# A change to a kernel

A Trainium2 kernel in raw Bass. Each change is traced through the code before it is run; then its result is given, and at the end why.

## The inputs

The reference program's inputs, by name, type and shape:

~~~text
x: float32 [16, 256, 256]
ctx_1024: float32 [16, 256, 256]
g_xattn: float32 [1]
g_ffn: float32 [1]
L0_xattn_W_kv: float32 [512, 256]
L0_xattn_b_kv: float32 [512]
L0_xattn_W_out: float32 [256, 256]
L0_xattn_b_out: float32 [256]
L0_ffn_gate_w: float32 [8, 256]
L0_ffn_w1: float32 [8, 256, 1024]
L0_ffn_w2: float32 [8, 1024, 256]
~~~

## The kernel

This version passes the check below. Parts that the changes do not touch are left out, as marked.

~~~python
from contextlib import ExitStack
import concourse.bass as bass
from concourse import mybir
def flamingo_gated_block_kernel(nc, x, ctx_in, g_xattn, g_ffn, W_kv, b_kv, W_out, b_out, gate_w, w1, w2, out):
    fp32 = mybir.dt.float32
    bf16 = mybir.dt.bfloat16
    f32r = mybir.dt.float32r
    u32 = mybir.dt.uint32
    ALU = mybir.AluOpType
    ACT = mybir.ActivationFunctionType
    AX = mybir.AxisListType
    B, T, D = x.shape
    E, _, F = w1.shape
    P = 128
    H = 16
    DK = D // H
    CAP = 2 * T // E
    G = 4
    BG = B // G
    J = T // P
    TG = BG * J
    DC = D // P
    FC = F // P
    PR = BG // 2
    EARLY, LATE, ROUTING = (11, 11), (12, 13), (4, 12)
    HV, HP = max(LATE), H - min(ROUTING)
    EPS = 1e-5
    Q = 4
    FQ = F // Q
    NT = G * TG
    NE = G * E
    LAG = 3
    XB = 6
    N0 = E + LAG
    R0 = BG * E
    R2 = J * R0
    n1 = NT - N0 + 1
    gl = G - 1
    routing = lambda s: s % TG == 2 and s > TG
    heads = lambda t: ROUTING if routing(t) else LATE if t >= N0 - 1 else EARLY
    assert 2 * CAP == P and TG == E and BG == 4 and n1 == NE - E - 2
    x_t = x.rearrange("b (j p) c -> (b j) p c", p=P)
    c_t = ctx_in.rearrange("b (j p) c -> (b j) p c", p=P)
# ... lines 44 to 47 left out
    w1x_d = nc.dram_tensor("w1_parts", [E * Q, P, 2, DC, FQ], fp32).ap()
    xn_d = [nc.dram_tensor(f"xn_scratch{g}", [TG * P, D], fp32).ap() for g in range(G)]
    es = ExitStack()
    with es:
        def sb(name, shape, dt=fp32):
            return es.enter_context(nc.sbuf_tensor(name, shape, dt))
        def sb_overlaid(first, second):
            with nc.sbuf_tensor(*first) as one:
                pass
            return one, sb(*second)
        def sem(name):
            return es.enter_context(nc.semaphore(name))
        def sems(name, k):
            return [sem(f"{name}{i}") for i in range(k)]
        ident = sb("ident", [P, P])
        minus_ident = sb("minus_ident", [P, P], f32r)
        ones_b = sb("ones_b", [3, P], bf16)
        neg_half = sb("neg_half", [P, 2])
# ... lines 66 to 72 left out
        xt = sb("xt", [P, XB, D])
# ... lines 74 to 86 left out
        S = sb("S", [P, H * DK])
        Sc = sb("Sc", [P, H * DK])
# ... lines 89 to 93 left out
        x2 = sb("x2", [P, 2, D])
        x_junk = sb("x_junk", [P, D])
        x_sum = sb("x_sum", [P, 1])
        x_mean = sb("x_mean", [P, 2])
        x_square = sb("x_square", [P, 1])
        x_shift = sb("x_shift", [P, 1])
        eps = sb("eps", [P, 1])
# ... lines 101 to 103 left out
        x2_mean = sb("x2_mean", [P, 2])
        x2_shift = sb("x2_shift", [P, 1])
        ve = sb("ve", [P, 2])
        rs = sb("rs", [P, 2])
        xn = sb("xn", [P, 2, D])
        xnT = sb("xnT", [P, DC, P])
        lg = sb("lg", [P, J, BG, E])
# ... lines 111 to 120 left out
        earlier = sb("earlier", [R0, CAP])
# ... lines 122 to 129 left out
        w1in, w1s = sb_overlaid(("w1in", [P, Q, 2, DC, FQ], fp32), ("w1s", [P, Q, 2, DC, FQ], f32r))
        w2l, w2s = sb_overlaid(("w2l", [P, 2, FC, D], f32r), ("w2s", [P, 2, FC, D], fp32))
        w1raw = sb("w1raw", [P, 2, Q, DC, FQ])
        w2h = sb("w2h", [P, FC, D], f32r)
        hp0 = sb("hp0", [P, FC, BG * CAP], f32r)
        hh = [hp0[:, :, :], hp1[:, 0:FC * BG * CAP].rearrange("p (f n) -> p f n", f=FC)]
        ys = sb("ys", [P, 2, PR, D])
        bank = [es.enter_context(nc.psum_tensor(f"bank{i}", [P, 512], fp32)) for i in range(8)]
        KV, S0, S1, HB, YB, XT = bank[0:2], bank[2], bank[3], bank[4:6], bank[6], bank[7]
        LB = HB + [YB, XT]
        rest_loaded = sem("rest_loaded")
        setup_loaded, setup_b, gates_loaded, gates_tanh = sem("setup_loaded"), sem("setup_b"), sem("gates_loaded"), sem("gates_tanh")
        ident_ready, consts_ready, base_ready = sem("ident_ready"), sem("consts_ready"), sem("base_ready")
        setup_t, setup_ev = sem("setup_t"), sem("setup_ev")
        bias_rows, bias_step, bias_moved = sem("bias_rows"), sem("bias_step"), sem("bias_moved")
        grec_ready, eps_ready, ve_set, shift_ready = sem("grec_ready"), sem("eps_ready"), sem("ve_set"), sem("shift_ready")
        shift2_ready = sem("shift2_ready")
        x_loaded, c_loaded = sems("x_loaded", XB), sems("c_loaded", 2)
        ctT_psum, ctT_ready, kv_psum, kvs_ready = sem("ctT_psum"), sem("ctT_ready"), sem("kv_psum"), sem("kvs_ready")
        x_step, vex_ready, x2_step, ve_ready, rs_ready = (
            sem("x_step"), sem("vex_ready"), sem("x2_step"), sem("ve_ready"), sem("rs_ready"))
        q_ready, xn_ready = sem("q_ready"), sem("xn_ready")
        prodv_s, prodp_s, tree_s = sem("prodv_s"), sem("prodp_s"), sem("tree_s")
        Sv_done, Sp_done, mx_done, Sc_ready, E_ready, den_done, rden_done = (
            sem("Sv_done"), sem("Sp_done"), sem("mx_done"), sem("Sc_ready"), sem("E_ready"), sem("den_done"), sem("rden_done"))
        cov_done, cop_done, con_ready = sem("cov_done"), sem("cop_done"), sem("con_ready")
        coT_psum, coT_ready, wo_psum, x2_ready = sem("coT_psum"), sem("coT_ready"), sem("wo_psum"), sem("x2_ready")
# ... lines 157 to 168 left out
        raw_loaded, high_made, low_psum, low_made, parts_stored = (
            [sems("raw_even", Q), sems("raw_odd", Q)], sem("high_made"), sem("low_psum"), sem("low_made"), sems("parts_stored", Q))
# ... lines 171 to 175 left out
        def _(sp):
            def load_x(t):
                if t >= XB:
                    sp.wait_ge(x2_ready, t - XB + 1)
                sp.dma_start(xt[:, t % XB, :], x_t[t]).then_inc(x_loaded[t % XB], 16)
            def load_c(t):
                if t >= 2:
                    sp.wait_ge(ctT_psum, t - 1)
                sp.dma_start(ct[:, t % 2, :], c_t[t]).then_inc(c_loaded[t % 2], 16)
            def store_x2(t):
                sp.wait_ge(x2_ready, t + 1)
                sp.dma_start(o_t[t], x2[:, t % 2, :]).then_inc(x2_stored[t % 2], 16)
            def store_xn(t):
                sp.wait_ge(xn_ready, t + 1)
                sp.dma_start(xn_d[t // TG][P * (t % TG):P * (t % TG) + P, :], xn[:, t % 2, :]).then_inc(xn_stored[t % 2], 16)
            def load_w1(n, k):
                if n > 0:
                    sp.wait_ge(h_psum, Q * (n - 1) + k + 1)
                sp.dma_start(w1in[:, k], w1x_d[Q * (n % E) + k]).then_inc(w1_loaded[k], 16)
            def load_raw(e, k):
                if e > 1:
                    sp.wait_ge(low_psum, Q * (e - 2) + k + 1)
                sp.dma_start(w1raw[:, e % 2, k], w1_q[e, k]).then_inc(raw_loaded[e % 2][k], 16)
            def store_parts(e, k):
                sp.wait_ge(low_made, Q * e + k + 1)
                sp.dma_start(w1x_d[Q * e + k], w1s[:, k].bitcast(fp32)).then_inc(parts_stored[k], 16)
            def load_w2(n):
                if n >= 2:
                    sp.wait_ge(y_psum, 2 * (n - 1))
                sp.dma_start(w2s[:, n % 2, :, :], w2_d[n % E]).then_inc(w2_loaded[n % 2], 16)
# ... lines 206 to 228 left out
            for s in range(NT):
                n = s - N0
                if s + 3 < NT:
                    load_c(s + 3)
                if s == N0 - 1:
                    for k in range(Q):
                        sp.wait_ge(parts_stored[k], 16 * E)
                        load_w1(0, k)
                if 0 <= n and n + 1 < NE:
                    for k in range(2):
                        load_w1(n + 1, k)
                if s + 4 < NT:
                    load_x(s + 4)
                if s < E:
                    for k in range(2):
                        store_parts(s, k)
                        if s + 2 < E:
                            load_raw(s + 2, k)
                if 2 <= s <= NT + 1:
                    store_xn(s - 2)
                if s < E:
                    for k in range(2, Q):
                        store_parts(s, k)
                        if s + 2 < E:
                            load_raw(s + 2, k)
                if 0 <= n and n + 1 < NE:
                    for k in range(2, Q):
                        load_w1(n + 1, k)
# ... lines 257 to 277 left out
        def _(pool):
            def share(heads, in0, in1, dst, n_tree, done, root=None):
                full = [P, heads, DK, DK]
                in0, in1 = in0.unsqueeze(1).broadcast_to(full), in1.unsqueeze(2).broadcast_to(full)
                pv = prod_p[:, 0:heads * DK * DK].rearrange("p (h a b) -> p h a b", a=DK, b=DK)
                pool.tensor_tensor(pv, in0, in1, ALU.mult).then_inc(prodp_s, 1)
                if root is not None:
                    rsqrt(root)
                pool.wait_ge(prodp_s, n_tree + 1)
                src = prod_p[:, 0:heads * DK * DK].rearrange("p (r b) -> p r b", b=DK)
                for k, buf in enumerate((tree_a, tree_b, tree_c)):
                    w = DK >> (k + 1)
                    nxt = buf[:, 0:heads * DK * w].rearrange("p (r b) -> p r b", b=w)
                    pool.tensor_tensor(nxt, src[:, :, 0:w], src[:, :, w:2 * w], ALU.add).then_inc(tree_s, 1)
                    pool.wait_ge(tree_s, 3 * n_tree + k + 1)
                    src = nxt
                pool.tensor_tensor(dst.rearrange("p (r b) -> p r b", b=1), src[:, :, 0:1], src[:, :, 1:2], ALU.add).then_inc(done, 1)
            def rsqrt(n):
                if n < NT:
                    pool.wait_ge(vex_ready, n + 1)
                if n >= 3:
                    pool.wait_ge(ve_ready, n - 2)
                if n >= 1:
                    pool.wait_ge(q_ready, min(n, NT))
                if n >= 4:
                    pool.wait_ge(xn_ready, n - 3)
                pool.tensor_tensor(rs[:, :], ve[:, :], neg_half[:, :], ALU.pow).then_inc(rs_ready, 1)
            def scores(t):
                hk = heads(t)[0]
                qi = q[:, t % 2, :].rearrange("p (h d) -> p h d", d=DK)[:, hk:H, :]
                Kv = kvs[:, t % 2, 0:D].rearrange("p (t d) -> p t d", d=DK)
                pool.wait_ge(q_ready, t + 1)
                pool.wait_ge(kvs_ready, t + 1)
                if t > 0:
                    pool.wait_ge(Sc_ready, t)
                share(H - hk, Kv, qi, S[:, hk * DK:H * DK], 2 * t, Sp_done, t + 1 if routing(t) else None)
            def values(t):
                hc = heads(t)[1]
                Vv = kvs[:, t % 2, D:2 * D].rearrange("p (d t) -> p d t", t=DK)
                Ev = Ex[:, :].rearrange("p (h t) -> p h t", t=DK)[:, hc:H, :]
                pool.wait_ge(E_ready, t + 1)
                if t > 0:
                    pool.wait_ge(con_ready, t)
                share(H - hc, Vv, Ev, co[:, hc * DK:H * DK], 2 * t + 1, cop_done)
            def gather(n):
                g, e = n // E, n % E
                if e == 0:
                    pool.wait_ge(ids_ready, 2 * (g + 1))
                    for stored in xn_stored:
                        pool.wait_ge(stored, 16 * (TG // 2) * (g + 1))
                if n >= 2:
                    pool.wait_ge(xt_psum, n - 1)
                for p in range(PR):
                    pool.indirect_dma_start(out=xg[:, n % 2, p, :], out_offset=None, in_=xn_d[g][:, :],
                                            in_offset=bass.IndirectOffsetOnAxis(ap=ids[:, g % 2, p * E + e:p * E + e + 1], axis=0)
                                            ).then_inc(xg_loaded[n % 2][p], 16)
            def add_rows(n):
                g, e = n // E, n % E
                if e == 0:
                    for stored in x2_stored:
                        pool.wait_ge(stored, 16 * (TG // 2) * (g + 1))
                for p in range(PR):
                    pool.wait_ge(y_ready, 2 * n + p + 1)
                    if n > 0:
                        pool.wait_ge(added[p], 16 * n)
                    pool.indirect_dma_start(out=out_rows[:, :],
                                            out_offset=bass.IndirectOffsetOnAxis(ap=ids[:, g % 2, p * E + e:p * E + e + 1], axis=0),
                                            in_=ys[:, n % 2, p, :], in_offset=None, element_offset=g * TG * P * D,
                                            compute_op=ALU.add).then_inc(added[p], 16)
            def rows_in(s):
                m = s - E - 1
                if m >= 0 and m % E != 0 and m < NE:
                    gather(m)
            def first_rows_in(s):
                m = s - E - 2
                if m >= 0 and m % E == 0 and m < NE:
                    gather(m)
            def rows_out(s):
                if 0 <= s - N0 - 2 < NE:
                    add_rows(s - N0 - 2)
# ... lines 358 to 374 left out
            for s in range(NT):
                scores(s)
                if not routing(s):
                    rsqrt(s + 1)
                rows_out(s)
                first_rows_in(s)
                if not routing(s):
                    rows_in(s)
                values(s)
                if routing(s):
                    rows_in(s)
            rsqrt(NT + 1)
            gather(n1 + 1)
            rsqrt(NT + 2)
            add_rows(n1 - 3)
            add_rows(n1 - 2)
            gather(n1 + 2)
# ... lines 392 to 400 left out
        def _(dve):
            def wait_apart(sem, value):
                dve.wait_ge(sem, value)
                dve.memset(spare[:, :], 0.0)
            def products(heads, in0, in1, dst, n, done):
                full = [P, heads, DK, DK]
                in0, in1 = in0.unsqueeze(1).broadcast_to(full), in1.unsqueeze(2).broadcast_to(full)
                pv = prod_v[:, 0:heads * DK * DK].rearrange("p (h a b) -> p h a b", a=DK, b=DK)
                dve.tensor_tensor(pv, in0, in1, ALU.mult).then_inc(prodv_s, 1)
                dve.wait_ge(prodv_s, n + 1)
                dve.tensor_reduce(dst, prod_v[:, 0:heads * DK * DK].rearrange("p (r b) -> p r b", b=DK), axis=AX.X, op=ALU.add).then_inc(done, 1)
            def residual(t):
                dve.wait_ge(wo_psum, t + 1)
                if t >= 2:
                    dve.wait_ge(x2_stored[t % 2], 16 * (t // 2))
                dve.scalar_tensor_tensor(x2[:, t % 2, :], S0[:, 0:D], tanh_g[:, 0:1], xt[:, t % XB, :],
                                         ALU.mult, ALU.add).then_inc(x2_ready, 1)
            def tile(t):
                hk, hc = heads(t)
                kvp = KV[t % 2]
                row_max, row_rec = kvp[:, 0:H], kvp[:, H:2 * H]
                Kp = kvp[:, 0:D].rearrange("p (t d) -> p t d", d=DK)
                Vp = kvp[:, D:2 * D].rearrange("p (d t) -> p d t", t=DK)
                qi = q[:, t % 2, :].rearrange("p (h d) -> p h d", d=DK)[:, 0:hk, :]
                Ev = Ex[:, :].rearrange("p (h t) -> p h t", t=DK)
                dve.wait_ge(kvs_ready, t + 1)
                dve.wait_ge(q_ready, t + 1)
                products(hk, Kp, qi, S[:, 0:hk * DK], 2 * t, Sv_done)
                if routing(t):
                    choose_tokens(t // TG - 1)
                dve.wait_ge(Sp_done, t + 1)
                dve.wait_ge(Sv_done, t + 1)
                Sv = S[:, :].rearrange("p (h t) -> p h t", t=DK)
                dve.reduce_max(row_max, Sv, AX.X).then_inc(mx_done, 1)
                dve.wait_ge(mx_done, t + 1)
                if t > 0:
                    dve.wait_ge(E_ready, t)
                dve.tensor_tensor(Sc[:, :].rearrange("p (h t) -> p h t", t=DK), Sv,
                                  row_max.unsqueeze(2).broadcast_to([P, H, DK]), ALU.subtract).then_inc(Sc_ready, 1)
                if t > 0:
                    residual(t - 1)
                if routing(t):
# ... lines 443 to 462 left out
            def gate_start(g):
                dve.wait_ge(lg_ready, TG * (g + 1))
                dve.reduce_max(gmx, v8(lg), AX.X).then_inc(gstep, 1)
                dve.wait_ge(gstep, 3 * g + 1)
                dve.tensor_tensor(v8(lgs), v8(lg), bc(gmx), ALU.subtract).then_inc(gstep, 1)
# ... lines 468 to 474 left out
            def take_probs(g):
                dve.wait_ge(prT_psum, g + 1)
                dve.tensor_copy(work[:, :], XT[0:R2, 0:P]).then_inc(work_ready, 1)
                wait_apart(work_ready, g + 1)
                if g > 0:
                    dve.wait_ge(route_psum, g)
# ... lines 481 to 509 left out
            def choose_tokens(g):
                take_probs(g)
                top_rounds(g, range(CAP // 8))
                lists_out(g)
# ... lines 514 to 527 left out
            def low_tokens(n):
                dve.wait_ge(xh_ready, n + 1)
                dve.tensor_tensor(xin[:, n % 2, 1].rearrange("p c n -> p (c n)"), XT[:, :],
                                  xin[:, n % 2, 0].rearrange("p c n -> p (c n)").bitcast(fp32), ALU.subtract).then_inc(xin_ready, 1)
# ... lines 532 to 587 left out
        def _(act):
            def copy(dst, src, done):
                act.activation(dst, src, ACT.Copy).then_inc(done, 1)
            def take_ctT(t):
                act.wait_ge(ctT_psum, t + 1)
                copy(ctT[:, :, :].rearrange("p c t -> p (c t)"), S0[:, 0:D], ctT_ready)
            def take_kv(t):
                act.wait_ge(kv_psum, t + 1)
                if t >= 2:
                    act.wait_ge(cop_done, t - 1)
                copy(kvs[:, t % 2, :], KV[t % 2][:, :], kvs_ready)
            def exponentials(t):
                act.wait_ge(Sc_ready, t + 1)
                if t > 0:
                    act.wait_ge(cov_done, t)
                    act.wait_ge(cop_done, t)
                act.activation(Ex[:, :], Sc[:, :], ACT.Exp, scale=DK ** -0.5).then_inc(E_ready, 1)
            def take_coT(t):
                act.wait_ge(coT_psum, t + 1)
                copy(coT[:, :, :].rearrange("p c t -> p (c t)"), S1[:, 0:D], coT_ready)
            def x_stats(t):
                act.wait_ge(x_loaded[t % XB], 16 * (t // XB) + 16)
                act.activation(x_junk[:, :], xt[:, t % XB, :], ACT.Copy, accum_out=x_sum[:, :]).then_inc(x_step, 1)
                act.wait_ge(x_step, 3 * t + 1)
                act.activation(x_mean[:, t % 2:t % 2 + 1], x_sum[:, :], ACT.Copy, scale=-1.0 / D).then_inc(x_step, 1)
                act.wait_ge(x_step, 3 * t + 2)
                act.activation(x_junk[:, :], xt[:, t % XB, :], ACT.Square, bias=x_mean[:, t % 2:t % 2 + 1],
                               accum_out=x_square[:, :]).then_inc(x_step, 1)
                act.wait_ge(x_step, 3 * t + 3)
                if t > 0:
                    act.wait_ge(rs_ready, t)
                act.activation(ve[:, 0:1], x_square[:, :], ACT.Identity, bias=eps[:, :], scale=1.0 / D).then_inc(vex_ready, 1)
            def x2_stats(t):
                act.wait_ge(x2_ready, t + 1)
                act.activation(x_junk[:, :], x2[:, t % 2, :], ACT.Copy, accum_out=x2_sum[:, :]).then_inc(x2_step, 1)
                act.wait_ge(x2_step, 3 * t + 1)
                act.activation(x2_mean[:, t % 2:t % 2 + 1], x2_sum[:, :], ACT.Copy, scale=-1.0 / D).then_inc(x2_step, 1)
                act.wait_ge(x2_step, 3 * t + 2)
                act.activation(x_junk[:, :], x2[:, t % 2, :], ACT.Square, bias=x2_mean[:, t % 2:t % 2 + 1],
                               accum_out=x2_square[:, :]).then_inc(x2_step, 1)
                act.wait_ge(x2_step, 3 * t + 3)
                act.wait_ge(rs_ready, t + 3)
                act.activation(ve[:, 1:2], x2_square[:, :], ACT.Identity, bias=eps[:, :], scale=1.0 / D).then_inc(ve_ready, 1)
            def make_q(t):
                act.wait_ge(rs_ready, t + 1)
                act.activation(x_shift[:, :], x_mean[:, t % 2:t % 2 + 1], ACT.Copy, scale=rs[:, 0:1]).then_inc(shift_ready, 1)
                act.wait_ge(shift_ready, t + 1)
                if t >= 2:
                    act.wait_ge(Sv_done, t - 1)
                    act.wait_ge(Sp_done, t - 1)
                act.activation(q[:, t % 2, :], xt[:, t % XB, :], ACT.Identity, bias=x_shift[:, :], scale=rs[:, 0:1]).then_inc(q_ready, 1)
            def make_xn(t):
                act.wait_ge(rs_ready, t + 4)
                act.activation(x2_shift[:, :], x2_mean[:, t % 2:t % 2 + 1], ACT.Copy, scale=rs[:, 1:2]).then_inc(shift2_ready, 1)
                act.wait_ge(shift2_ready, t + 1)
                if t >= 2:
                    act.wait_ge(xnT_psum, t - 1)
                    act.wait_ge(xn_stored[t % 2], 16 * (t // 2))
                act.activation(xn[:, t % 2, :], x2[:, t % 2, :], ACT.Identity, bias=x2_shift[:, :], scale=rs[:, 1:2]).then_inc(xn_ready, 1)
            def take_xnT(t):
                act.wait_ge(xnT_psum, t + 1)
                copy(xnT[:, :, :].rearrange("p c t -> p (c t)"), S1[:, 0:D], xnT_ready)
            def take_logits(t):
                act.wait_ge(lg_psum, t + 1)
                i = t % TG
                copy(lg[:, i % J, i // J, :], S1[:, D:D + E], lg_ready)
            def gate_exp(g):
                act.wait_ge(gstep, 3 * g + 2)
                act.activation(pe_[:, :, :, :].rearrange("p j b e -> p (j b e)"),
                               lgs[:, :, :, :].rearrange("p j b e -> p (j b e)"), ACT.Exp).then_inc(gexp_ready, 1)
            def take_xh(n):
                act.wait_ge(xt_psum, n + 1)
                copy(xin[:, n % 2, 0].rearrange("p c n -> p (c n)"), XT[:, :], xh_ready)
            def gelu(n, k):
                act.wait_ge(h_psum, Q * n + k + 1)
                act.activation(hT[:, n % 2, 2 * k:2 * k + 2, :].rearrange("p f n -> p (f n)"), HB[k % 2][:, :], ACT.Gelu).then_inc(h_ready, 1)
# ... lines 664 to 673 left out
            def make_high(e, k):
                act.wait_ge(raw_loaded[e % 2][k], 16 * (e // 2 + 1))
                if e > 0:
                    act.wait_ge(parts_stored[k], 16 * e)
                copy(w1s[:, k, 0], w1raw[:, e % 2, k], high_made)
            def take_low(e, k):
                act.wait_ge(low_psum, Q * e + k + 1)
                copy(w1s[:, k, 1], LB[k][:, :].rearrange("p (c f) -> p c f", c=DC), low_made)
            for a in range(DC):
                rows = W_kv[2 * P * a:2 * P * (a + 1), :].rearrange("(n two) c -> two n c", two=2)
                for kv in range(2):
# ... lines 685 to 703 left out
            make_q(0)
            take_ctT(1)
            x_stats(1)
            for s in range(N0 - 1):
                if s > 0:
                    take_coT(s - 1)
                take_kv(s + 1)
                if s < E:
                    make_high(s, 0)
                    make_high(s, 1)
                exponentials(s)
                if s < E:
                    take_low(s, 0)
                    take_low(s, 1)
                make_q(s + 1)
                if s >= 2:
                    make_xn(s - 2)
                if s < E:
                    make_high(s, 2)
                    make_high(s, 3)
                x_stats(s + 2)
                if s >= 2:
                    take_xnT(s - 2)
                if s < E:
                    take_low(s, 2)
                    take_low(s, 3)
                if s >= 2:
                    take_logits(s - 2)
                if routing(s + 1):
                    gate_exp(s // TG - 1)
                take_ctT(s + 2)
                if s >= 1:
                    x2_stats(s - 1)
            for s in range(N0 - 1, NT):
                n = s - N0
                if routing(s):
# ... lines 740 to 743 left out
                    take_coT(s - 1)
                    take_kv(s + 1)
                    make_xn(s - 2)
                    x_stats(s + 2)
                    make_q(s + 1)
                    act.activation(exp_warm[:, :], tanh_g[:, 0:1], ACT.Exp)
                    take_xnT(s - 2)
# ... lines 751 to 768 left out
                exponentials(s)
                take_xh(n + 1)
                make_xn(s - 2)
                if s + 2 < NT:
                    x_stats(s + 2)
                if routing(s + 1):
                    make_q(s + 1)
                take_xnT(s - 2)
# ... lines 777 to 825 left out
        def _(pe):
            def transposes(dst, src, n):
                for c in range(n):
                    ins = pe.transpose(dst[:, P * c:P * (c + 1)], src[:, P * c:P * (c + 1)], ident[:, :])
                return ins
            def ctx_transposes(t):
                pe.wait_ge(c_loaded[t % 2], 16 * (t // 2) + 16)
                if 2 <= t <= N0:
                    pe.wait_ge(ctT_ready, t)
                    pe.wait_ge(x2_ready, t - 2)
                elif t > N0:
                    pe.wait_ge(x2_ready, t - 2)
                transposes(S0, ct[:, t % 2, :], DC).then_inc(ctT_psum, 1)
            def project_kv(t):
                pe.wait_ge(ctT_ready, t + 1)
                if t >= 2:
                    pe.wait_ge(cov_done, t - 1)
                for c in range(DC):
                    pe.matmul(KV[t % 2][:, :], ctT[:, c, :], wkvT[:, c, :], start=(c == 0), stop=False)
                if t == 0:
                    pe.wait_ge(bias_step, 5)
                    for k in range(3):
                        ins = pe.matmul(KV[0][:, :], ones_b[0:1, :], bias_pc[0:1, k, 0:2 * D], start=False, stop=(k == 2))
                    ins.then_inc(kv_psum, 1)
                    return
                if t == 1:
                    pe.wait_ge(bias_moved, 3 * 16)
                pe.matmul(KV[t % 2][:, :], ones_b[:, :], bias_b[:, 0:2 * D], start=False, stop=True).then_inc(kv_psum, 1)
            def co_transposes(t):
                pe.wait_ge(con_ready, t + 1)
                if t >= 2:
                    pe.wait_ge(lg_ready, t - 1)
                transposes(S1, con[:, :], DC).then_inc(coT_psum, 1)
            def project_out(t):
                pe.wait_ge(coT_ready, t + 1)
                for c in range(DC):
                    pe.matmul(S0[:, 0:D], coT[:, c, :], woT[:, c, :], start=(c == 0), stop=False)
                pe.matmul(S0[:, 0:D], ones_b[:, :], bias_b[:, 2 * D:3 * D], start=False, stop=True).then_inc(wo_psum, 1)
            def xn_transposes(t):
                pe.wait_ge(xn_ready, t + 1)
                if t == NT - 1:
                    pe.wait_ge(lg_ready, t)
                transposes(S1, xn[:, t % 2, :], DC).then_inc(xnT_psum, 1)
            def logits(t):
                pe.wait_ge(xnT_ready, t + 1)
                for c in range(DC):
                    ins = pe.matmul(S1[:, D:D + E], xnT[:, c, :], gwT[:, c, :], start=(c == 0), stop=(c == DC - 1))
                ins.then_inc(lg_psum, 1)
            def prob_transposes(g):
                pe.wait_ge(pr_ready, g + 1)
                pe.wait_ge(xin_ready, E * g if g < gl else n1 + 1)
                pe.transpose(XT[0:R2, 0:P], pr[:, :, :, :].rearrange("p j b e -> p (j b e)"), ident[:, :]).then_inc(prT_psum, 1)
            def route_columns(g):
                pe.wait_ge(lists_ready, 2 * (g + 1))
                pe.wait_ge(xin_ready, E * g)
                for v in range(2):
                    ins = pe.matmul(XT[:, T + R0 * v:T + R0 * (v + 1)], lists2[:, v].rearrange("r b s -> r (b s)"),
                                    ident[0:R0, 0:R0], start=True, stop=True)
                ins.then_inc(route_psum, 1)
# ... lines 885 to 896 left out
            def hidden(n, k):
                pe.wait_ge(w1_loaded[k], 16 * (n + 1))
                if k == 0:
                    pe.wait_ge(xin_ready, n + 1)
                if 4 * n + k >= 2:
                    pe.wait_ge(h_ready, 4 * n + k - 1)
                terms = [(c, w, x_) for c in range(DC) for w, x_ in ((0, 0), (0, 1), (1, 0))]
                for f in range(2):
                    for m, (c, w, x_) in enumerate(terms):
                        ins = pe.matmul(HB[k % 2][:, D * f:D * (f + 1)], w1in[:, k, w, c, P * f:P * (f + 1)].bitcast(f32r),
                                        xin[:, n % 2, x_, c, :], start=(m == 0), stop=(m == len(terms) - 1))
                ins.then_inc(h_psum, 1)
            def outputs(n, p):
# ... lines 910 to 921 left out
                for f in range(FC):
# ... lines 923 to 929 left out
                    ins = pe.matmul(dst, hl[:, n % 2, f, cols], w2h[:, f, :], start=False, stop=(f == FC - 1))
                ins.then_inc(y_psum, 1)
            def low_part(e, k):
                pe.wait_ge(high_made, Q * e + k + 1)
                if e > 0:
                    pe.wait_ge(low_made, Q * (e - 1) + k + 1)
                pe.matmul(LB[k][:, :], ident[:, :], w1raw[:, e % 2, k].rearrange("p c f -> p (c f)"), start=True, stop=False)
                pe.matmul(LB[k][:, :], minus_ident[:, :], w1s[:, k, 0].rearrange("p c f -> p (c f)"),
                          start=False, stop=True).then_inc(low_psum, 1)
            pe.wait_ge(ident_ready, 2)
            ctx_transposes(0)
            pe.wait_ge(setup_loaded, 4 * 16)
            for c in range(DC):
# ... lines 943 to 954 left out
            pe.wait_ge(setup_ev, 2 * DC)
            pe.wait_ge(minus_ready, 1)
            for s in range(N0 - 1):
                if s > 0:
                    co_transposes(s - 1)
                project_kv(s + 1)
                if s > 0:
                    project_out(s - 1)
                if s < E:
                    for k in range(2):
                        low_part(s, k)
                if s >= 2:
                    xn_transposes(s - 2)
                if s < E:
                    for k in range(2, Q):
                        low_part(s, k)
                if s >= 2:
                    logits(s - 2)
                ctx_transposes(s + 2)
            pe.wait_ge(low_made, Q * E)
            for s in range(N0 - 1, NT):
                n = s - N0
                if n >= 0 and s + 1 < NT:
                    ctx_transposes(s + 1)
                if routing(s):
                    prob_transposes(s // TG - 1)
                if n >= 0:
                    hidden(n, 0)
                    hidden(n, 1)
                co_transposes(s - 1)
# ... lines 985 to 1044 left out
_INS = ['x', 'ctx_1024', 'g_xattn', 'g_ffn', 'L0_xattn_W_kv', 'L0_xattn_b_kv', 'L0_xattn_W_out', 'L0_xattn_b_out',
        'L0_ffn_gate_w', 'L0_ffn_w1', 'L0_ffn_w2']
_OUTS = [((16, 256, 256), 'float32')]
def kernel(**inputs):
# ... lines 1049 to 1054 left out
    for name in _INS:
        a = _np.ascontiguousarray(inputs[name])
        arrays[f"in_{name}_dram"] = a
        args.append(nc.dram_tensor(f"in_{name}_dram", a.shape, _mybir.dt.from_np(a.dtype), kind="ExternalInput").ap())
    for i, (shape, dtype) in enumerate(_OUTS):
        dt = _mybir.dt.from_np(_np.dtype(dtype))
        args.append(nc.dram_tensor(f"out_{i}_dram", shape, dt, kind="ExternalOutput").ap())
# ... lines 1062 to 1066 left out
~~~

## The check

Each version is built for the chip and then run in the instruction-level simulator with its race detector on. The run must end, and the outputs must be finite and agree with the reference within bounds. A version can fail by a data race, a semaphore race, a deadlock, NaN or inf, wrong values, a read of memory that it has not written, or a refusal by the build. The simulator fills memory that was never written with NaN and refuses most reads of bytes that still belong to an earlier tile.

## Change 1, to the kernel above

~~~diff
--- before.py
+++ after.py
@@ -22,7 +22,8 @@
     DC = D // P
     FC = F // P
     PR = BG // 2
-    EARLY, LATE, ROUTING = (11, 11), (12, 13), (4, 12)
+    START, EARLY, LATE, FIRST_ROUTING, ROUTING = (11, 11), (12, 11), (12, 13), (9, 8), (4, 12)
+    HR = 8
     HV, HP = max(LATE), H - min(ROUTING)
     EPS = 1e-5
     Q = 4
@@ -37,7 +38,11 @@
     n1 = NT - N0 + 1
     gl = G - 1
     routing = lambda s: s % TG == 2 and s > TG
-    heads = lambda t: ROUTING if routing(t) else LATE if t >= N0 - 1 else EARLY
+    summed = lambda t: 0 < t < N0
+    heads = lambda t: (START if t == 0 else FIRST_ROUTING if t == N0 - 1 else EARLY if t < N0 - 1 else
+                       ROUTING if routing(t) else LATE)
+    Sc_count = lambda t: t + 1 + min(t, N0 - 1)
+    quarters = lambda s: [divmod(i, Q) for i in range(3 * s, min(3 * s + 3, Q * E))]
     assert 2 * CAP == P and TG == E and BG == 4 and n1 == NE - E - 2
     x_t = x.rearrange("b (j p) c -> (b j) p c", p=P)
     c_t = ctx_in.rearrange("b (j p) c -> (b j) p c", p=P)
@@ -94,7 +99,8 @@
         x2 = sb("x2", [P, 2, D])
         x_junk = sb("x_junk", [P, D])
         x_sum = sb("x_sum", [P, 1])
-        x_mean = sb("x_mean", [P, 2])
+        sum_max = sb("sum_max", [P, HR])
+        x_mean = sb("x_mean", [P, 4])
         x_square = sb("x_square", [P, 1])
         x_shift = sb("x_shift", [P, 1])
         eps = sb("eps", [P, 1])
@@ -104,7 +110,7 @@
         x2_mean = sb("x2_mean", [P, 2])
         x2_shift = sb("x2_shift", [P, 1])
         ve = sb("ve", [P, 2])
-        rs = sb("rs", [P, 2])
+        rs = sb("rs", [P, 2, 2])
         xn = sb("xn", [P, 2, D])
         xnT = sb("xnT", [P, DC, P])
         lg = sb("lg", [P, J, BG, E])
@@ -131,12 +137,13 @@
         w2l, w2s = sb_overlaid(("w2l", [P, 2, FC, D], f32r), ("w2s", [P, 2, FC, D], fp32))
         w1raw = sb("w1raw", [P, 2, Q, DC, FQ])
         w2h = sb("w2h", [P, FC, D], f32r)
-        hp0 = sb("hp0", [P, FC, BG * CAP], f32r)
+        hp0, prod_s = sb_overlaid(("hp0", [P, FC, BG * CAP], f32r), ("prod_s", [P, DK * HR * DK], fp32))
         hh = [hp0[:, :, :], hp1[:, 0:FC * BG * CAP].rearrange("p (f n) -> p f n", f=FC)]
         ys = sb("ys", [P, 2, PR, D])
         bank = [es.enter_context(nc.psum_tensor(f"bank{i}", [P, 512], fp32)) for i in range(8)]
         KV, S0, S1, HB, YB, XT = bank[0:2], bank[2], bank[3], bank[4:6], bank[6], bank[7]
-        LB = HB + [YB, XT]
+        LB = HB + [XT]
+        SP = YB[:, 0:HR * DK]
         rest_loaded = sem("rest_loaded")
         setup_loaded, setup_b, gates_loaded, gates_tanh = sem("setup_loaded"), sem("setup_b"), sem("gates_loaded"), sem("gates_tanh")
         ident_ready, consts_ready, base_ready = sem("ident_ready"), sem("consts_ready"), sem("base_ready")
@@ -150,6 +157,7 @@
             sem("x_step"), sem("vex_ready"), sem("x2_step"), sem("ve_ready"), sem("rs_ready"))
         q_ready, xn_ready = sem("q_ready"), sem("xn_ready")
         prodv_s, prodp_s, tree_s = sem("prodv_s"), sem("prodp_s"), sem("tree_s")
+        prods_ready, sums_psum = sem("prods_ready"), sem("sums_psum")
         Sv_done, Sp_done, mx_done, Sc_ready, E_ready, den_done, rden_done = (
             sem("Sv_done"), sem("Sp_done"), sem("mx_done"), sem("Sc_ready"), sem("E_ready"), sem("den_done"), sem("rden_done"))
         cov_done, cop_done, con_ready = sem("cov_done"), sem("cop_done"), sem("con_ready")
@@ -191,6 +199,8 @@
             def load_w1(n, k):
                 if n > 0:
                     sp.wait_ge(h_psum, Q * (n - 1) + k + 1)
+                if n < E:
+                    sp.wait_ge(parts_stored[k], 16 * (n + 1))
                 sp.dma_start(w1in[:, k], w1x_d[Q * (n % E) + k]).then_inc(w1_loaded[k], 16)
             def load_raw(e, k):
                 if e > 1:
@@ -232,25 +242,22 @@
                     load_c(s + 3)
                 if s == N0 - 1:
                     for k in range(Q):
-                        sp.wait_ge(parts_stored[k], 16 * E)
                         load_w1(0, k)
                 if 0 <= n and n + 1 < NE:
                     for k in range(2):
                         load_w1(n + 1, k)
                 if s + 4 < NT:
                     load_x(s + 4)
-                if s < E:
-                    for k in range(2):
-                        store_parts(s, k)
-                        if s + 2 < E:
-                            load_raw(s + 2, k)
+                for e, k in quarters(s)[0:1]:
+                    store_parts(e, k)
+                    if e + 2 < E:
+                        load_raw(e + 2, k)
                 if 2 <= s <= NT + 1:
                     store_xn(s - 2)
-                if s < E:
-                    for k in range(2, Q):
-                        store_parts(s, k)
-                        if s + 2 < E:
-                            load_raw(s + 2, k)
+                for e, k in quarters(s)[1:3]:
+                    store_parts(e, k)
+                    if e + 2 < E:
+                        load_raw(e + 2, k)
                 if 0 <= n and n + 1 < NE:
                     for k in range(2, Q):
                         load_w1(n + 1, k)
@@ -295,13 +302,13 @@
             def rsqrt(n):
                 if n < NT:
                     pool.wait_ge(vex_ready, n + 1)
-                if n >= 3:
-                    pool.wait_ge(ve_ready, n - 2)
-                if n >= 1:
-                    pool.wait_ge(q_ready, min(n, NT))
                 if n >= 4:
-                    pool.wait_ge(xn_ready, n - 3)
-                pool.tensor_tensor(rs[:, :], ve[:, :], neg_half[:, :], ALU.pow).then_inc(rs_ready, 1)
+                    pool.wait_ge(ve_ready, n - 3)
+                if n >= 2:
+                    pool.wait_ge(q_ready, min(n - 1, NT))
+                if n >= 6:
+                    pool.wait_ge(xn_ready, n - 5)
+                pool.tensor_tensor(rs[:, n % 2, :], ve[:, :], neg_half[:, :], ALU.pow).then_inc(rs_ready, 1)
             def scores(t):
                 hk = heads(t)[0]
                 qi = q[:, t % 2, :].rearrange("p (h d) -> p h d", d=DK)[:, hk:H, :]
@@ -309,8 +316,8 @@
                 pool.wait_ge(q_ready, t + 1)
                 pool.wait_ge(kvs_ready, t + 1)
                 if t > 0:
-                    pool.wait_ge(Sc_ready, t)
-                share(H - hk, Kv, qi, S[:, hk * DK:H * DK], 2 * t, Sp_done, t + 1 if routing(t) else None)
+                    pool.wait_ge(Sc_ready, Sc_count(t - 1))
+                share(H - hk, Kv, qi, S[:, hk * DK:H * DK], 2 * t, Sp_done, 1 if t == 0 else t + 2 if routing(t) else None)
             def values(t):
                 hc = heads(t)[1]
                 Vv = kvs[:, t % 2, D:2 * D].rearrange("p (d t) -> p d t", t=DK)
@@ -375,7 +382,7 @@
             for s in range(NT):
                 scores(s)
                 if not routing(s):
-                    rsqrt(s + 1)
+                    rsqrt(s + 2)
                 rows_out(s)
                 first_rows_in(s)
                 if not routing(s):
@@ -383,9 +390,9 @@
                 values(s)
                 if routing(s):
                     rows_in(s)
-            rsqrt(NT + 1)
+            rsqrt(NT + 2)
             gather(n1 + 1)
-            rsqrt(NT + 2)
+            rsqrt(NT + 3)
             add_rows(n1 - 3)
             add_rows(n1 - 2)
             gather(n1 + 2)
@@ -409,6 +416,17 @@
                 dve.tensor_tensor(pv, in0, in1, ALU.mult).then_inc(prodv_s, 1)
                 dve.wait_ge(prodv_s, n + 1)
                 dve.tensor_reduce(dst, prod_v[:, 0:heads * DK * DK].rearrange("p (r b) -> p r b", b=DK), axis=AX.X, op=ALU.add).then_inc(done, 1)
+            def summed_products(t, half):
+                h0, h1 = HR // 2 * half, HR // 2 * (half + 1)
+                full = [P, DK, HR // 2, DK]
+                Kp = KV[t % 2][:, 0:D].rearrange("p (t d) -> p d t", d=DK).unsqueeze(2).broadcast_to(full)
+                qi = q[:, t % 2, :].rearrange("p (h d) -> p d h", d=DK)[:, :, h0:h1].unsqueeze(3).broadcast_to(full)
+                pv = prod_s[:, :].rearrange("p (d h t) -> p d h t", d=DK, t=DK)[:, :, h0:h1, :]
+                dve.wait_ge(kvs_ready, t + 1)
+                dve.wait_ge(q_ready, t + 1)
+                if t > 1:
+                    dve.wait_ge(sums_psum, t - 1)
+                dve.tensor_tensor(pv, Kp, qi, ALU.mult).then_inc(prods_ready, 1)
             def residual(t):
                 dve.wait_ge(wo_psum, t + 1)
                 if t >= 2:
@@ -421,22 +439,35 @@
                 row_max, row_rec = kvp[:, 0:H], kvp[:, H:2 * H]
                 Kp = kvp[:, 0:D].rearrange("p (t d) -> p t d", d=DK)
                 Vp = kvp[:, D:2 * D].rearrange("p (d t) -> p d t", t=DK)
-                qi = q[:, t % 2, :].rearrange("p (h d) -> p h d", d=DK)[:, 0:hk, :]
+                h0 = HR if summed(t) else 0
+                qi = q[:, t % 2, :].rearrange("p (h d) -> p h d", d=DK)[:, h0:hk, :]
                 Ev = Ex[:, :].rearrange("p (h t) -> p h t", t=DK)
                 dve.wait_ge(kvs_ready, t + 1)
                 dve.wait_ge(q_ready, t + 1)
-                products(hk, Kp, qi, S[:, 0:hk * DK], 2 * t, Sv_done)
+                products(hk - h0, Kp, qi, S[:, h0 * DK:hk * DK], 2 * t, Sv_done)
+                if summed(t + 1):
+                    summed_products(t + 1, 0)
                 if routing(t):
                     choose_tokens(t // TG - 1)
+                if t > 0:
+                    dve.wait_ge(E_ready, t)
+                Sv = S[:, :].rearrange("p (h t) -> p h t", t=DK)
+                Sd = Sc[:, :].rearrange("p (h t) -> p h t", t=DK)
+                if summed(t):
+                    dve.wait_ge(sums_psum, t)
+                    Sm = SP.rearrange("p (h t) -> p h t", t=DK)
+                    dve.reduce_max(sum_max[:, :], Sm, AX.X).then_inc(mx_done, 1)
+                    dve.wait_ge(mx_done, Sc_count(t) - 1)
+                    dve.tensor_tensor(Sd[:, 0:HR], Sm, sum_max[:, :].unsqueeze(2).broadcast_to([P, HR, DK]),
+                                      ALU.subtract).then_inc(Sc_ready, 1)
                 dve.wait_ge(Sp_done, t + 1)
                 dve.wait_ge(Sv_done, t + 1)
-                Sv = S[:, :].rearrange("p (h t) -> p h t", t=DK)
-                dve.reduce_max(row_max, Sv, AX.X).then_inc(mx_done, 1)
-                dve.wait_ge(mx_done, t + 1)
-                if t > 0:
-                    dve.wait_ge(E_ready, t)
-                dve.tensor_tensor(Sc[:, :].rearrange("p (h t) -> p h t", t=DK), Sv,
-                                  row_max.unsqueeze(2).broadcast_to([P, H, DK]), ALU.subtract).then_inc(Sc_ready, 1)
+                dve.reduce_max(row_max[:, h0:H], Sv[:, h0:H], AX.X).then_inc(mx_done, 1)
+                dve.wait_ge(mx_done, Sc_count(t))
+                dve.tensor_tensor(Sd[:, h0:H], Sv[:, h0:H], row_max[:, h0:H].unsqueeze(2).broadcast_to([P, H - h0, DK]),
+                                  ALU.subtract).then_inc(Sc_ready, 1)
+                if summed(t + 1):
+                    summed_products(t + 1, 1)
                 if t > 0:
                     residual(t - 1)
                 if routing(t):
@@ -597,7 +628,7 @@
                     act.wait_ge(cop_done, t - 1)
                 copy(kvs[:, t % 2, :], KV[t % 2][:, :], kvs_ready)
             def exponentials(t):
-                act.wait_ge(Sc_ready, t + 1)
+                act.wait_ge(Sc_ready, Sc_count(t))
                 if t > 0:
                     act.wait_ge(cov_done, t)
                     act.wait_ge(cop_done, t)
@@ -609,9 +640,9 @@
                 act.wait_ge(x_loaded[t % XB], 16 * (t // XB) + 16)
                 act.activation(x_junk[:, :], xt[:, t % XB, :], ACT.Copy, accum_out=x_sum[:, :]).then_inc(x_step, 1)
                 act.wait_ge(x_step, 3 * t + 1)
-                act.activation(x_mean[:, t % 2:t % 2 + 1], x_sum[:, :], ACT.Copy, scale=-1.0 / D).then_inc(x_step, 1)
+                act.activation(x_mean[:, t % 4:t % 4 + 1], x_sum[:, :], ACT.Copy, scale=-1.0 / D).then_inc(x_step, 1)
                 act.wait_ge(x_step, 3 * t + 2)
-                act.activation(x_junk[:, :], xt[:, t % XB, :], ACT.Square, bias=x_mean[:, t % 2:t % 2 + 1],
+                act.activation(x_junk[:, :], xt[:, t % XB, :], ACT.Square, bias=x_mean[:, t % 4:t % 4 + 1],
                                accum_out=x_square[:, :]).then_inc(x_step, 1)
                 act.wait_ge(x_step, 3 * t + 3)
                 if t > 0:
@@ -626,24 +657,24 @@
                 act.activation(x_junk[:, :], x2[:, t % 2, :], ACT.Square, bias=x2_mean[:, t % 2:t % 2 + 1],
                                accum_out=x2_square[:, :]).then_inc(x2_step, 1)
                 act.wait_ge(x2_step, 3 * t + 3)
-                act.wait_ge(rs_ready, t + 3)
+                act.wait_ge(rs_ready, t + 4)
                 act.activation(ve[:, 1:2], x2_square[:, :], ACT.Identity, bias=eps[:, :], scale=1.0 / D).then_inc(ve_ready, 1)
             def make_q(t):
                 act.wait_ge(rs_ready, t + 1)
-                act.activation(x_shift[:, :], x_mean[:, t % 2:t % 2 + 1], ACT.Copy, scale=rs[:, 0:1]).then_inc(shift_ready, 1)
+                act.activation(x_shift[:, :], x_mean[:, t % 4:t % 4 + 1], ACT.Copy, scale=rs[:, t % 2, 0:1]).then_inc(shift_ready, 1)
                 act.wait_ge(shift_ready, t + 1)
                 if t >= 2:
                     act.wait_ge(Sv_done, t - 1)
                     act.wait_ge(Sp_done, t - 1)
-                act.activation(q[:, t % 2, :], xt[:, t % XB, :], ACT.Identity, bias=x_shift[:, :], scale=rs[:, 0:1]).then_inc(q_ready, 1)
+                act.activation(q[:, t % 2, :], xt[:, t % XB, :], ACT.Identity, bias=x_shift[:, :], scale=rs[:, t % 2, 0:1]).then_inc(q_ready, 1)
             def make_xn(t):
-                act.wait_ge(rs_ready, t + 4)
-                act.activation(x2_shift[:, :], x2_mean[:, t % 2:t % 2 + 1], ACT.Copy, scale=rs[:, 1:2]).then_inc(shift2_ready, 1)
+                act.wait_ge(rs_ready, t + 5)
+                act.activation(x2_shift[:, :], x2_mean[:, t % 2:t % 2 + 1], ACT.Copy, scale=rs[:, t % 2, 1:2]).then_inc(shift2_ready, 1)
                 act.wait_ge(shift2_ready, t + 1)
                 if t >= 2:
                     act.wait_ge(xnT_psum, t - 1)
                     act.wait_ge(xn_stored[t % 2], 16 * (t // 2))
-                act.activation(xn[:, t % 2, :], x2[:, t % 2, :], ACT.Identity, bias=x2_shift[:, :], scale=rs[:, 1:2]).then_inc(xn_ready, 1)
+                act.activation(xn[:, t % 2, :], x2[:, t % 2, :], ACT.Identity, bias=x2_shift[:, :], scale=rs[:, t % 2, 1:2]).then_inc(xn_ready, 1)
             def take_xnT(t):
                 act.wait_ge(xnT_psum, t + 1)
                 copy(xnT[:, :, :].rearrange("p c t -> p (c t)"), S1[:, 0:D], xnT_ready)
@@ -678,7 +709,7 @@
                 copy(w1s[:, k, 0], w1raw[:, e % 2, k], high_made)
             def take_low(e, k):
                 act.wait_ge(low_psum, Q * e + k + 1)
-                copy(w1s[:, k, 1], LB[k][:, :].rearrange("p (c f) -> p c f", c=DC), low_made)
+                copy(w1s[:, k, 1], LB[(Q * e + k) % 3][:, :].rearrange("p (c f) -> p c f", c=DC), low_made)
             for a in range(DC):
                 rows = W_kv[2 * P * a:2 * P * (a + 1), :].rearrange("(n two) c -> two n c", two=2)
                 for kv in range(2):
@@ -704,36 +735,34 @@
             make_q(0)
             take_ctT(1)
             x_stats(1)
+            x_stats(2)
+            make_q(1)
             for s in range(N0 - 1):
+                parts = quarters(s)
+                take_kv(s + 1)
                 if s > 0:
                     take_coT(s - 1)
-                take_kv(s + 1)
-                if s < E:
-                    make_high(s, 0)
-                    make_high(s, 1)
+                make_high(*parts[0])
+                make_high(*parts[1])
+                take_low(*parts[0])
                 exponentials(s)
-                if s < E:
-                    take_low(s, 0)
-                    take_low(s, 1)
-                make_q(s + 1)
+                if s + 2 < N0:
+                    make_q(s + 2)
                 if s >= 2:
                     make_xn(s - 2)
-                if s < E:
-                    make_high(s, 2)
-                    make_high(s, 3)
-                x_stats(s + 2)
+                take_low(*parts[1])
+                make_high(*parts[2])
+                if s >= 1:
+                    x2_stats(s - 1)
+                x_stats(s + 3)
                 if s >= 2:
                     take_xnT(s - 2)
-                if s < E:
-                    take_low(s, 2)
-                    take_low(s, 3)
+                take_low(*parts[2])
                 if s >= 2:
                     take_logits(s - 2)
                 if routing(s + 1):
                     gate_exp(s // TG - 1)
                 take_ctT(s + 2)
-                if s >= 1:
-                    x2_stats(s - 1)
             for s in range(N0 - 1, NT):
                 n = s - N0
                 if routing(s):
@@ -744,7 +773,11 @@
                     take_coT(s - 1)
                     take_kv(s + 1)
                     make_xn(s - 2)
-                    x_stats(s + 2)
+                    x_stats(s + 3)
+                    for e, k in quarters(s):
+                        make_high(e, k)
+                    for e, k in quarters(s):
+                        take_low(e, k)
                     make_q(s + 1)
                     act.activation(exp_warm[:, :], tanh_g[:, 0:1], ACT.Exp)
                     take_xnT(s - 2)
@@ -769,8 +802,8 @@
                 exponentials(s)
                 take_xh(n + 1)
                 make_xn(s - 2)
-                if s + 2 < NT:
-                    x_stats(s + 2)
+                if s + 3 < NT:
+                    x_stats(s + 3)
                 if routing(s + 1):
                     make_q(s + 1)
                 take_xnT(s - 2)
@@ -874,6 +907,8 @@
             def prob_transposes(g):
                 pe.wait_ge(pr_ready, g + 1)
                 pe.wait_ge(xin_ready, E * g if g < gl else n1 + 1)
+                if g == 0:
+                    pe.wait_ge(low_made, Q * E - 2)
                 pe.transpose(XT[0:R2, 0:P], pr[:, :, :, :].rearrange("p j b e -> p (j b e)"), ident[:, :]).then_inc(prT_psum, 1)
             def route_columns(g):
                 pe.wait_ge(lists_ready, 2 * (g + 1))
@@ -931,11 +966,19 @@
                 ins.then_inc(y_psum, 1)
             def low_part(e, k):
                 pe.wait_ge(high_made, Q * e + k + 1)
-                if e > 0:
-                    pe.wait_ge(low_made, Q * (e - 1) + k + 1)
-                pe.matmul(LB[k][:, :], ident[:, :], w1raw[:, e % 2, k].rearrange("p c f -> p (c f)"), start=True, stop=False)
-                pe.matmul(LB[k][:, :], minus_ident[:, :], w1s[:, k, 0].rearrange("p c f -> p (c f)"),
+                i = Q * e + k
+                if i >= 3:
+                    pe.wait_ge(low_made, i - 2)
+                pe.matmul(LB[i % 3][:, :], ident[:, :], w1raw[:, e % 2, k].rearrange("p c f -> p (c f)"), start=True, stop=False)
+                pe.matmul(LB[i % 3][:, :], minus_ident[:, :], w1s[:, k, 0].rearrange("p c f -> p (c f)"),
                           start=False, stop=True).then_inc(low_psum, 1)
+            def score_sums(t):
+                pe.wait_ge(prods_ready, 2 * t)
+                if t > 1:
+                    pe.wait_ge(Sc_ready, Sc_count(t - 1))
+                for d in range(DK):
+                    ins = pe.matmul(SP, ident[:, :], prod_s[:, HR * DK * d:HR * DK * (d + 1)], start=(d == 0), stop=(d == DK - 1))
+                ins.then_inc(sums_psum, 1)
             pe.wait_ge(ident_ready, 2)
             ctx_transposes(0)
             pe.wait_ge(setup_loaded, 4 * 16)
@@ -955,29 +998,31 @@
             pe.wait_ge(setup_ev, 2 * DC)
             pe.wait_ge(minus_ready, 1)
             for s in range(N0 - 1):
+                parts = quarters(s)
+                project_kv(s + 1)
                 if s > 0:
                     co_transposes(s - 1)
-                project_kv(s + 1)
+                low_part(*parts[0])
                 if s > 0:
                     project_out(s - 1)
-                if s < E:
-                    for k in range(2):
-                        low_part(s, k)
+                low_part(*parts[1])
                 if s >= 2:
                     xn_transposes(s - 2)
-                if s < E:
-                    for k in range(2, Q):
-                        low_part(s, k)
+                score_sums(s + 1)
+                low_part(*parts[2])
                 if s >= 2:
                     logits(s - 2)
                 ctx_transposes(s + 2)
-            pe.wait_ge(low_made, Q * E)
             for s in range(N0 - 1, NT):
                 n = s - N0
                 if n >= 0 and s + 1 < NT:
                     ctx_transposes(s + 1)
                 if routing(s):
                     prob_transposes(s // TG - 1)
+                for e, k in quarters(s):
+                    low_part(e, k)
+                if n == 0:
+                    pe.wait_ge(low_made, Q * E)
                 if n >= 0:
                     hidden(n, 0)
                     hidden(n, 1)
~~~

### Trace

1. Hunks in order.
 - Constants: new head splits START/EARLY/FIRST_ROUTING, HR, `summed`, `Sc_count`, `quarters`.
 - SBUF: `sum_max`; `x_mean` has 4 columns; `rs` is a two-slot ring; `prod_s` overlays `hp0`.
 - PSUM: `LB` has three banks; `SP` lies in `YB`. New semaphores: `prods_ready`, `sums_psum`.
 - SP: `load_w1` waits on `parts_stored[k]`; the `16 * E` wait goes; stores follow `quarters(s)`.
 - Pool: `rsqrt` runs one tile further ahead; `scores` waits use `Sc_count`.
 - DVE: `summed_products`; `tile` splits the maximum and subtraction.
 - ACT: new `rs`/`x_mean` indices, step order and split schedule; tail of the split at s = 10.
 - PE: low-part ring, `score_sums`, step order, a `low_made` wait in `prob_transposes`, tail low parts at s = 10.

2. Sizes. The shapes give B=16, T=256, D=256. TG = 4·2 = 8 = E, so NT=32, N0=11, NE=32, n1=22; DK=16. `gelu` covers `2 * k:2 * k + 2` for four k, consistent with FC=8, F=1024, FQ=256. `hp0` is 8·256·4 = 8192 bytes per partition and `prod_s` is 16·8·16·4 = 8192, so the overlay fits. The other growth is tens of bytes.

3. Do the `Sc_ready` counts agree? Tile 0 gives 1, and tiles 1 to 10 give 2 each: `Sc_count(1)`=3, `Sc_count(10)`=21, `Sc_count(11)`=22. The first `mx_done` wait at tile t is `Sc_count(t) - 1` = 2t, and earlier tiles gave 2t−1, so the new maximum makes exactly 2t. Consistent on the printed lines; part of `tile` is left out.

4. Summed scores. `prod_s` is laid out (d h t). Sixteen identity matmuls accumulate the d slices into `SP`, the first with `start=(d == 0)`, giving the (h t) sums of heads 0 to 7. `Kp` is the one PSUM input beside SBUF `q`; `Sm` is the one PSUM input beside `sum_max`. That respects the one-PSUM-tensor-input limit the Trainium skill's PSUM page states. Overwriting `prod_s` for tile t waits `sums_psum` t−1. Overwriting `SP` waits `Sc_ready` at `Sc_count(t - 1)`. Tile 1 has no predecessor.

5. Could the look-ahead starve DVE? Tile t needs `kvs_ready` and `q_ready` at t+2. `take_kv(t+1)` opens ACT step t, and `make_q(t+1)` comes at step t−1 (tile 1's in the prologue). `score_sums(t+1)` follows `project_out(t-1)` on PE and needs only work of tile t that precedes `residual(t-1)`. No cycle here.

6. `rs` ring. `rsqrt(n)` overwrites slot n−2; `make_q(n-2)` is closed by `q_ready` n−1. The second column came from `x2_stats(n-6)`, closed by `xn_ready` n−5. `make_xn(t)` reads slot t%2, written by `rsqrt(t+4)`, after `rs_ready` t+5. `rsqrt(1)` now runs inside `scores(0)`, before `x_stats(2)` needs `rs_ready` 2. `x_mean` with four columns covers tiles s+1 to s+3.

7. Low-part ring. Quarter i = 4e+k uses bank i%3 and waits `low_made` i−2, which is quarter i−3 taken. Steps 0 to 9 handle i = 0..29; step 10 handles 30 and 31. Quarter 29 uses `XT` (29%3 = 2). `prob_transposes(0)` waits `low_made` 30, so `XT` is free; 30 and 31 use the `HB` banks, and `hidden(0, 0)` waits for 32.

8. What replaces the removed `sp.wait_ge(parts_stored[k], 16 * E)`? `load_w1(0, k)` now waits `parts_stored[k]` at 16·1, meaning expert 0's parts are in DRAM. That covers the read of `w1x_d`. The destination is `w1in[:, k]`, and `w1in, w1s = sb_overlaid(...)` gives both names the same bytes at equal shape, 4096 bytes per partition per quarter. The old wait also proved every store from `w1s` finished.

9. SP by hand at that point. Step 9 issues `store_parts(6, 3)`, `store_parts(7, 0)`, `store_parts(7, 1)`, i = 27, 28, 29. Step 10 waits in `load_c(13)` for `ctT_psum` 12, from `ctx_transposes(11)` at PE step 9, then calls `load_w1(0, 0)`. `parts_stored[0]` passed 16 long before. The load writes the bytes `store_parts(7, 0)` reads, and similarly for k=1. Does anything order them? Reaching 128 on `parts_stored[0]` would, but the printed waits demand at most 112 (`make_high(7, 0)` with 16·7). `load_c(13)` concerns `ctT_psum`, not the store. Both DMAs issue from SP, but the Trainium skill's DMA page says two DMAs on one queue are not ordered, only a completion semaphore does it. `store_parts(7, 1)` is issued once `low_made` is 30, shortly before the load of the same bytes, so a real overlap is also likely. This is an unordered read and write of SBUF.

10. Quarters 2 and 3 of expert 7 are worse: `make_high(7, 2)` belongs to ACT step 10 and, of the stores, waits only `parts_stored[2]` 112, while `load_w1(0, 2)` writes the same bytes. Even if timing were kind, expert 0's loaded weights and expert 7's parts would overwrite each other.

11. Tail order at s = 10. ACT runs `take_coT(s - 1)`, i.e. `take_coT(9)` waiting `coT_psum` 10, before `make_high(7, 2)`. PE runs `low_part(7, 2)`, waiting `high_made` 31, before `co_transposes(9)`, the tenth increment of `coT_psum`. Steps 0 to 9 yield nine `coT_psum` and thirty `high_made`. Lines 740 to 743 are left out, but they lie before `take_coT` and carry no change; with the printed order the two engines wait on each other. A hang therefore also stands, later than step 9: `load_w1(0, 0)` needs only `ctT_psum` 12 from PE step 9 and an old `parts_stored` value.

12. Remaining places. The `prod_s` overlay ends with `score_sums(10)`, before `hidden(0, 0)` in PE order; the writer of `hh` is not printed. `make_q(11)` falls to the routing step 10, since `s + 2 < N0` stops at `make_q(10)`.

13. Weighing. Two faults are on the page: the load into bytes still being stored (steps 8 to 10), unordered on every schedule, and the ACT/PE cycle (step 11). The load is issued before the engines stall, so the race detector should meet it first. The forecast is a data race on `w1in`/`w1s`, with the hang as the runner-up.

Verdict before the run: it fails with a data race (chance of passing: 2 in 100).

### Result

The version failed with a data race.

~~~text
PsumBankConflict: PSUM bank conflict (core 0): PE WRITE(bank0) and the earlier DVE WRITE(bank0) both use PSUM bank 0, partitions 0-31, and nothing orders them: the earlier instruction is DVE instruction #20 and engine PE is only synchronized with DVE instructions through #19.
Prior Instruction I-2304 : DVE Reciprocal wait:S[den_done]>=1 out=[dt.float32@bank0_set+16:[[512, 128], [1, 16]]] in=[dt.float32@den_set:[[16, 128], [1, 16]]]  update:S[rden_done]++1
Current Instruction I-6032 :  PE Matmult wait:S[cov_done]>=1 out=[dt.float32@bank0_set:[[512, 128], [1, 512]]] in=[dt.float32@wkvT_set:[[1024, 128], [1, 512]], dt.float32@ctT_set:[[256, 128], [1, 128]]] start_tensor_calc=True stop_tensor_calc=False tile_size=(128, 128) tile_position=(0, 0) 
~~~

## Trying a fix

The message pairs PE's first matmul of `project_kv(2)` into bank0, waiting `cov_done` 1, with DVE's Reciprocal #20 writing tile 0's `row_rec` there; PE knows DVE only through #19. Formerly `co_transposes(0)` preceded it and waited `con_ready` 1. The change moved `project_kv(s + 1)` ahead, losing that order. A repair must order each KV bank's reuse after its normalisation; `con_ready` t−1 inside `project_kv` does so and keeps the new PE order. Two later reorderings need mending as well. Steps 8 to 10: `load_w1(0, k)` must follow expert 7's stores, so it moves behind them and waits 16·8 = 128. Step 11: ACT waits `coT_psum` 10 while PE waits `high_made` 31, so ACT's last high parts move ahead of `take_coT`.

~~~diff
--- before.py
+++ after.py
@@ -241,7 +241,4 @@
                 if s + 3 < NT:
                     load_c(s + 3)
-                if s == N0 - 1:
-                    for k in range(Q):
-                        load_w1(0, k)
                 if 0 <= n and n + 1 < NE:
                     for k in range(2):
@@ -259,4 +256,8 @@
                     if e + 2 < E:
                         load_raw(e + 2, k)
+                if s == N0 - 1:
+                    for k in range(Q):
+                        sp.wait_ge(parts_stored[k], 16 * E)
+                        load_w1(0, k)
                 if 0 <= n and n + 1 < NE:
                     for k in range(2, Q):
@@ -771,10 +772,10 @@
                         gelu(n, 0)
                         gelu(n, 1)
+                    for e, k in quarters(s):
+                        make_high(e, k)
                     take_coT(s - 1)
                     take_kv(s + 1)
                     make_xn(s - 2)
                     x_stats(s + 3)
-                    for e, k in quarters(s):
-                        make_high(e, k)
                     for e, k in quarters(s):
                         take_low(e, k)
@@ -873,5 +874,5 @@
                 pe.wait_ge(ctT_ready, t + 1)
                 if t >= 2:
-                    pe.wait_ge(cov_done, t - 1)
+                    pe.wait_ge(con_ready, t - 1)
                 for c in range(DC):
                     pe.matmul(KV[t % 2][:, :], ctT[:, c, :], wkvT[:, c, :], start=(c == 0), stop=False)
~~~

`con_ready` t−1 comes after the reciprocal of tile t−2, and `co_transposes(s - 1)` needs one count more right afterwards, so the new wait adds no cycle. The last two stores precede the first weight loads, whose full counts of 128 are reachable. `make_high(7, 2)` and `make_high(7, 3)` need only earlier stores and loads, so PE can reach `co_transposes(9)`. The remaining risk is a hidden reader or writer in left-out lines, likely around the `hp0` overlay or the late ACT order. Chance of passing: 72 in 100.

The patched version passed the check.

The pass bears out the combined patch; no hunk was run alone, and the patched version was not run on a chip. It cures the conflict and keeps the new PE order, but holds `load_w1(0, 0)` and `load_w1(0, 1)` behind stores of other quarters. "needs one count more" is false: both waits ask `con_ready` s. That `con_ready` follows the reciprocal was inferred from left-out lines.

## Why change 1 failed

The deciding rule comes from the check's message and the Trainium skill's PSUM page: accesses by two engines to one bank and quadrant must be ordered. Before the change the `con_ready` wait in `co_transposes(s - 1)` did this, by PE's queue order, since `project_kv` itself waited only `cov_done` there too. A chip could be harmed: the page reports an error and wrong data where such accesses overlap. How often they would overlap there was not run.

The trace in hindsight. The kind was right by a wrong cause. Step 13 decided it, forecasting a "data race on `w1in`/`w1s`"; the report is a conflict on a KV bank. No step tested the move of `project_kv`.

Step 9: "the printed waits demand at most 112" is false: `load_w1(7, k)` asks 16·8 = 128, though after the load at issue. Its "two DMAs on one queue are not ordered" is also too broad for a store's read followed by a load's write. Within one ring, which is one queue of one DMA engine, a later packet's write comes after an earlier packet's read. For this store and load, order is missing only where different engines handle the same bytes, so "unordered on every schedule" in step 13 is not shown for quarters 0 and 1. Step 10 does not rest on this, because there ACT writes the bytes and the load is issued before the stores. Step 11: "needs only `ctT_psum` 12" is false: `store_parts(7, 1)`, earlier in SP's queue, waits `low_made` 30.

The runs leave both named faults unshown, but the printed lines support them. The patched version mended both along with the conflict, so its pass does not test either alone. Step 11 admits left-out lines.

To carry over. When a matmul into a PSUM bank is moved ahead of another PE instruction, list the waits it loses and check every user of that bank, including small scratch columns such as `row_rec`, against the waits that remain.
